# A change to a kernel

A Trainium2 kernel in raw Bass. Each change is traced through the code before it is run; then its result is given, and at the end why.

## The inputs

The reference program's inputs, by name, type and shape:

~~~text
L0_attn_a_x: float32 [16, 512, 256]
L0_attn_a_wq: float32 [256, 256]
L0_attn_a_bq: float32 [256]
L0_attn_a_wk: float32 [256, 256]
L0_attn_a_bk: float32 [256]
L0_attn_a_wv: float32 [256, 256]
L0_attn_a_bv: float32 [256]
L0_attn_a_wo: float32 [256, 256]
L0_attn_a_bo: float32 [256]
L0_attn_b_wq: float32 [256, 256]
L0_attn_b_bq: float32 [256]
L0_attn_b_wk: float32 [256, 256]
L0_attn_b_bk: float32 [256]
L0_attn_b_wv: float32 [256, 256]
L0_attn_b_bv: float32 [256]
L0_attn_b_wo: float32 [256, 256]
L0_attn_b_bo: float32 [256]
L0_attn_b_pw1: float32 [3, 128, 256]
L0_attn_b_pb1: float32 [3, 128]
L0_attn_b_pw2: float32 [3, 16, 128]
L0_attn_b_pb2: float32 [3, 16]
L0_attn_b_sw1: float32 [128, 256]
L0_attn_b_sb1: float32 [128]
L0_attn_b_sw2: float32 [3, 128]
L0_attn_b_sb2: float32 [3]
L0_ffn_Wg: float32 [256, 16]
L0_ffn_w1: float32 [16, 256, 1024]
L0_ffn_w2: float32 [16, 1024, 256]
~~~

## The kernel

This version passes the check below. Parts that the changes do not touch are left out, as marked.

~~~python
from contextlib import ExitStack
import concourse.bass as bass
from concourse import mybir
F32 = mybir.dt.float32
BF16 = mybir.dt.bfloat16
U32 = mybir.dt.uint32
ALU = mybir.AluOpType
ACT = mybir.ActivationFunctionType
AX = mybir.AxisListType
P = 128
BATCH, SEQ, D = 16, 512, 256
HEADS, HD = 16, 16
N_TOK = BATCH * SEQ
TILES = N_TOK // P
DC = D // P
EPS = 1e-5
def wait(eng, sem, value):
    if not isinstance(value, int) or value > 0:
        eng.wait_ge(sem, value)
# ... lines 20 to 58 left out
CH = 8
CHUNKS = TILES // CH
def ln_stats(nc, ch, bn, mean, tmp, done):
    half = lambda i: bn[:, :, i]
    ch.mark(nc.vector.tensor_tensor(mean[:, :], half(1), half(4), ALU.add))
    ch.mark(nc.vector.tensor_tensor(tmp[:, 0, :], half(2), half(5), ALU.add))
    ch.then(nc.vector.tensor_tensor(tmp[:, 1, :], half(1), half(4), ALU.subtract))
    ch.mark(nc.vector.tensor_scalar(mean[:, :], mean[:, :], 0.5, None, ALU.mult))
# ... lines 67 to 69 left out
def split3(nc, ch, rest, part, done):
    for i in range(3):
# ... lines 72 to 74 left out
        else:
            ch.then(copy)
            ch.then(nc.vector.tensor_tensor(rest[:, 1 - i % 2, :], rest[:, i % 2, :], part[:, i, :], ALU.subtract))
# ... lines 78 to 88 left out
BT = SEQ // P
# ... lines 90 to 98 left out
def stage_a(nc, x, wq, bq, wk, bk, wv, bv, wo, bo, tab, wg, tok, rows, out, taken, spare):
# ... lines 100 to 102 left out
    with Stage(nc, "a") as st:
# ... lines 104 to 138 left out
        before = sb("before", [P, P], BF16)
# ... lines 140 to 166 left out
        (w_in, b_in, col_in, tab_in, const, wt_ps, wt_ok, bsplit, bias_in, zeroed, filled,
         var1, sd1, sh1, xs1_ok, xt_ps, xt_ok, k_ps, k_ok, v_ps, v_ok, q_ps, first_ok, row_ok, prod_ok,
         s_ps, e_in, e_out, piece_ok, max_ps, m0_ok, e0_out, part_ok, sum_ps, p_ok,
         pb_ps, pv_dve, pv_act, ctx_ok, c0_ok, o_ps, x1_ok, var2, sd2, sh2, xs2_ok, xt2_ps, xt2_ok,
         lg_ps, ex_in, ex_out, hot_ok, cum_ps, seen_ok, placed, routed, scattered, dch, ach, pch) = [sem(n) for n in (
             "w_in b_in col_in tab_in const wt_ps wt_ok bsplit bias_in zeroed filled "
             "var1 sd1 sh1 xs1_ok xt_ps xt_ok k_ps k_ok v_ps v_ok q_ps first_ok row_ok prod_ok "
             "s_ps e_in e_out piece_ok max_ps m0_ok e0_out part_ok sum_ps p_ok "
             "pb_ps pv_dve pv_act ctx_ok c0_ok o_ps x1_ok var2 sd2 sh2 xs2_ok xt2_ps xt2_ok "
             "lg_ps ex_in ex_out hot_ok cum_ps seen_ok placed routed scattered dve_chain act_chain pool_chain").split()]
# ... lines 177 to 183 left out
        def window(a, lo, dims):
            return bass.AP(tensor=a.tensor, offset=a.offset + lo, ap=[list(a.ap[0])] + dims)
# ... lines 186 to 201 left out
        def _(pool):
            ch = Chain(pool, pch)
# ... lines 204 to 218 left out
            def sums(b, c):
                pool.wait_ge(pv_act, 4 * b + 2 * c + 2)
                wait(pool, o_ps, 2 * b)
# ... lines 222 to 225 left out
            def scatter(b):
                best, rden, idx, place, valid, at, miss = routing(b)
# ... lines 228 to 230 left out
                ch.then(pool.tensor_scalar(at, idx, float(CAP), None, ALU.mult))
                ch.then(pool.tensor_tensor(at, at, place, ALU.add))
                ch.mark(pool.tensor_tensor(pay[:, tile_of(b), GATE], rden, valid, ALU.mult))
                ch.mark(pool.tensor_copy(pay[:, tile_of(b), NUM], num))
                ch.then(pool.tensor_scalar(miss, at, -float(N_TOK), None, ALU.add))
                ch.then(pool.tensor_tensor(miss, miss, num, ALU.subtract))
                ch.then(pool.tensor_tensor(at, miss, valid, ALU.mult))
                ch.then(pool.tensor_scalar(at, at, float(N_TOK), None, ALU.add))
                ch.then(pool.tensor_tensor(at, at, num, ALU.add))
                pool.tensor_copy(slot[:, tile_of(b)], at).then_inc(routed, 1)
# ... lines 241 to 243 left out
                for t in range(BT * b, BT * b + BT):
                    pool.indirect_dma_start(rows[:, :], bass.IndirectOffsetOnAxis(ap=slot[:, t:t + 1], axis=0), pay[:, t, :], None).then_inc(scattered, 16)
# ... lines 246 to 254 left out
        def _(act):
# ... lines 256 to 267 left out
            def normalise1(b):
                act.wait_ge(sh1, b + 1)
                wait(act, xt_ps, b)
                for t in range(BT):
                    last = A(xs1[:, t, :], pay[:, BT * b + t, 0:D], ACT.Identity, scale=ln1[:, 1, t:t + 1], bias=ln1[:, 2, t:t + 1])
                last.then_inc(xs1_ok, 1)
            def turned1(b):
                act.wait_ge(xt_ps, b + 1)
                nc.scalar.copy(xT[:, :, :], p_w[:, :, :]).then_inc(xt_ok, 1)
            def keys(b, c):
                wait(act, prod_ok, 2 * b)
                act.wait_ge(k_ps, 2 * b + DC - c)
                A(kT[:, c, REACH:REACH + SEQ], p_w[:, c, :], ACT.Identity, bias=bcol[:, c:c + 1]).then_inc(k_ok, 1)
            def values(b):
                wait(act, pv_dve, 4 * (b - 1))
                for c in range(DC):
                    act.wait_ge(v_ps, 2 * b + DC - c)
                    A(vT[:, b % 2, c, REACH:REACH + SEQ], p_w[:, c, :], ACT.Identity, bias=bcol[:, DC + c:DC + c + 1],
                      accum_out=vsum[:, b % 2, c:c + 1]).then_inc(v_ok, 1)
            def first_keys(b, c):
                wait(act, s_ps, b)
# ... lines 289 to 291 left out
                A(prod[:, c, OFF, :], p_w[:, c, :], ACT.Copy, scale=kT[:, c, REACH:REACH + 1]).then_inc(first_ok, 1)
            def first_queries(b):
                ch.settle()
                for c in range(DC):
                    last = A(prod[:, c, OFF + 1, :], kT[:, c, REACH:REACH + SEQ], ACT.Copy, scale=q0[:, c:c + 1])
                last.then_inc(row_ok, 1)
            def broad(b, f):
# ... lines 299 to 301 left out
                for s, scale in ((S_FIRST, vT[:, b % 2, c, REACH:REACH + 1]), (S_MEAN, vsum[:, b % 2, c:c + 1])):
                    last = A(by_piece(pv[:, c, s, :])[:, :, u, :], p_b[:, :, s * PT:(s + 1) * PT], ACT.Copy, scale=scale)
# ... lines 304 to 307 left out
            def exponentials0(b):
                act.wait_ge(m0_ok, b + 1)
                A(e0[:, :], s7[:, OFF + 1, :], ACT.Exp, bias=rw[:, 3:4]).then_inc(e0_out, 1)
# ... lines 311 to 313 left out
            def normalise2(b):
                act.wait_ge(sh2, b + 1)
                wait(act, xt2_ps, b)
                for t in range(BT):
                    row = pay[:, BT * b + t, :]
                    last = A(xs2[:, t, :], row[:, 0:D], ACT.Identity, scale=row[:, RSTD:RSTD + 1], bias=shift2[:, t:t + 1])
# ... lines 320 to 328 left out
            for i in range(4):
                act.wait_ge(wt_ps, i + 1)
                A(wT[:, :, i * D:(i + 1) * D], p_b[:, i, :].rearrange("p (c n) -> p c n", c=DC), ACT.Copy, scale=0.25 if i == 0 else 1.0).then_inc(wt_ok, 1)
# ... lines 332 to 373 left out
        def _(dve):
            ch = Chain(dve, dch)
# ... lines 376 to 393 left out
            def products(b, c):
                dve.wait_ge(first_ok, 2 * b + c + 1)
                wait(dve, s_ps, b)
                V.tensor_tensor(prod[:, c, 0:OFF, :], p_w[:, c, :].unsqueeze(1).to_broadcast([P, OFF, SEQ]),
                                window(kT[:, c, :], 0, [[1, OFF], [1, SEQ]]), ALU.mult).then_inc(prod_ok, 1)
            def context(b, f):
# ... lines 400 to 402 left out
                wait(dve, ctx_ok, 2 * (b - 1) + c + 1)
# ... lines 404 to 413 left out
            def scores(b):
# ... lines 415 to 421 left out
                V.tensor_tensor(e6[:, :, :], s7[:, 0:OFF + 1, :], each(den), ALU.subtract).then_inc(e_in, 1)
# ... lines 423 to 457 left out
            def choose(b):
                best, rden, idx, place, valid, at, miss = routing(b)
                dve.wait_ge(lg_ps, b + 1)
                wait(dve, routed, b - 1)
                lg = by_tile(p_o[:, 0:BT * EXPERTS])
                ch.then(V.tensor_reduce(one(best), lg, AX.X, ALU.max))
                V.tensor_tensor(ex[:, :, :], lg, by_tok(best), ALU.subtract).then_inc(ex_in, 1)
# ... lines 465 to 470 left out
            def settle_places(b):
                best, rden, idx, place, valid, at, miss = routing(b)
# ... lines 473 to 535 left out
            ch.then(V.tensor_tensor(spare[:, 0, :, :], spare[:, 0, :, :], spare[:, 1, :, :], ALU.subtract))
        @block.tensor
        def _(pe):
# ... lines 539 to 545 left out
            def turned1(b):
                pe.wait_ge(xs1_ok, b + 1)
                wait(pe, prod_ok, 2 * b)
                turn(xs1, xt_ps)
            def turned2(b):
# ... lines 551 to 555 left out
                else:
                    wait(pe, xt2_ok, b)
                turn(xs2, xt2_ps)
            def project(at, c):
                for d in range(DC):
                    last = mm(p_w[:, c, :], wT[:, d, at + c * P:at + (c + 1) * P], xT[:, d, :], start=d == 0, stop=d == DC - 1)
                return last
            def keys(b, c):
                pe.wait_ge(xt_ok, b + 1)
                wait(pe, xt2_ok, b - 3)
# ... lines 566 to 574 left out
            def scores(b, c):
                if c == 0:
                    pe.wait_ge(row_ok, b + 1)
                    wait(pe, p_ok, b)
# ... lines 579 to 593 left out
            def broad(b, f):
                c, u = phases[f]
                pe.wait_ge(p_ok, b + 1)
                wait(pe, pv_act, 4 * b + f)
                for j in range(JG):
                    at = slice(32 * j, 32 * j + 32)
                    last = mm(p_b[:, j, :], sel_p[at, f * P:(f + 1) * P], pT[at, :, :].rearrange("p o t -> p (o t)"), start=True, stop=True)
                last.then_inc(pb_ps, 1)
            def answers_(b, i):
                if i == 0:
                    pe.wait_ge(c0_ok, b + 1)
                    wait(pe, hot_ok, b - 1)
                wait(pe, x1_ok, 2 * b + i)
# ... lines 607 to 613 left out
            def logits(b):
                pe.wait_ge(xt2_ok, b + 1)
                wait(pe, placed, b)
# ... lines 617 to 684 left out
def attention_tables(np):
    token = np.arange(SEQ)
    bias = lambda diff: (np.exp(np.float32(-0.5) * (diff / np.float32(2.0)) ** 2)
# ... lines 688 to 701 left out
    for o in range(OFF):
        j = i + o - REACH
        band[:, o, :] = np.where((j >= 0) & (j < SEQ), bias(i - j), np.float32(-1e9))
    band[:, OFF, :] = np.where(i > REACH, bias(i), np.float32(-1e9))
    band[:, OFF + 1, :] = bias(i)
    return np.concatenate([a.reshape(P, -1) for a in (sel_s, sel_p, same_head, piece_of, band)], 1).astype(np.float32)
def stage_experts(nc, name, w1, w2, rows, out, taken, spare, skip):
# ... lines 709 to 711 left out
    with Stage(nc, name) as st:
# ... lines 713 to 726 left out
        (const, xq_ok, xet_ps, xet_act, xet_dve, h_ps, h_act, h_dve, y_ps, y_ok, ye_free, go, dch, pch) = [sem(n) for n in (
            "const xq_ok xet_ps xet_act xet_dve h_ps h_act h_dve y_ps y_ok ye_free go dve_chain pool_chain").split()]
        w_in, xe_in, x_out = [[sem(f"{n}{k}") for k in range(2)] for n in ("w_in", "xe_in", "x_out")]
# ... lines 730 to 732 left out
        def _(sp):
            def weights_in(e, par):
                sp.dma_start(w1_s[:, par, :, :].unsqueeze(1), w1_v[bass.ds(e, 1)].rearrange("e p c f -> p e c f")).then_inc(w_in[par], 16)
                sp.dma_start(w2_s[:, par, :, :].unsqueeze(1), w2_v[bass.ds(e, 1)].rearrange("e p j n -> p e j n")).then_inc(w_in[par], 16)
            def tokens_in(e, par):
                sp.dma_start(xe[:, par, :, :].rearrange("p a n -> p (a n)").unsqueeze(1), rows_v[bass.ds(e, 1)].rearrange("e p n -> p e n")).then_inc(xe_in[par], 16)
# ... lines 739 to 742 left out
            with sp.Fori(0, EXPERTS // 2 - 1) as g:
                for par in range(2):
# ... lines 745 to 747 left out
                    sp.wait_ge(x_out[par], 16 * ET * (g + 1))
                    sp.sem_inc(ye_free, 1)
            for par in range(2):
                sp.wait_ge(x_out[par], 16 * ET * EXPERTS // 2)
        @block.gpsimd
        def _(pool):
            ch = Chain(pool, pch)
# ... lines 755 to 757 left out
            def put(e, par):
                for c in range(ET):
                    pool.wait_ge(y_ok, ET * e + c + 1 + YB)
                    pool.sem_inc(go, 1)
                    at = bass.IndirectOffsetOnAxis(ap=dest[:, par, c:c + 1], axis=0)
                    if skip:
                        dma = pool.indirect_dma_start(out[:, :], at, ye[:, par, c, :], None, bounds_check=N_TOK - 1, oob_is_err=False)
                    else:
                        dma = pool.indirect_dma_start(out[:, :], at, ye[:, par, c, :], None)
                    dma.then_inc(x_out[par], 16)
# ... lines 768 to 781 left out
        def _(dve):
            ch = Chain(dve, dch)
# ... lines 784 to 787 left out
            def enter_expert(e, par, half):
                dve.wait_ge(xe_in[par], 16 * half + 16)
                wait(dve, xet_ps, e)
                for c in range(ET):
                    V.tensor_scalar(xq[:, c, :], xe[:, par, c, 0:D], xe[:, par, c, MEAN:MEAN + 1], xe[:, par, c, RSTD:RSTD + 1],
                                    ALU.subtract, ALU.mult).then_inc(xq_ok, 1)
# ... lines 794 to 802 left out
            def answers_(e, par, half):
                dve.wait_ge(ye_free, e + 1)
                ch.then(V.tensor_tensor(place_t[:, :], xe[:, par, :, NUM], flat(taken[:, bass.ds(e, 1), :]), ALU.mult))
                ch.then(V.tensor_tensor(dest[:, par, :], place_t[:, :], flat(spare[:, 0, bass.ds(e, 1), :]), ALU.add))
# ... lines 807 to 827 left out
        def _(pe):
# ... lines 829 to 836 left out
            def hidden(e, par, half):
# ... lines 838 to 840 left out
                for j in range(FC):
                    wait(pe, (h_act, h_dve)[j % 2], FC // 2 * e + j // 2)
# ... lines 843 to 867 left out
def stage_moe(nc, name, x, wg, w1, w2, tok, rows, out, zero_rows, skip):
# ... lines 869 to 873 left out
    with Stage(nc, name) as st:
        sb, ps, sem = st.sb, st.ps, st.sem
        ident = sb("ident", [P, P])
        before = sb("before", [P, P], BF16)
# ... lines 878 to 913 left out
        (const, tab_in, varok, sdok, shift_ok, normed, xt_ps, xt_ok, lg_ps, ex_in, ex_out, hot_ok, cum_ps, seen_ok,
         routed, zeroed, filled, scattered, xq_ok, xet_ps, xet_act, xet_dve, h_ps, h_act, h_dve, y_ps, y_ok, ye_free, go, dch, pch) = [sem(n) for n in (
             "const tab_in varok sdok shift_ok normed xt_ps xt_ok lg_ps ex_in ex_out hot_ok cum_ps seen_ok "
             "routed zeroed filled scattered xq_ok xet_ps xet_act xet_dve h_ps h_act h_dve y_ps y_ok ye_free go dve_chain pool_chain ").split()]
        loaded, w_in, xe_in, x_out = [[sem(f"{n}{k}") for k in range(2)] for n in (
            "loaded", "w_in", "xe_in", "x_out")]
        YB = 2
        block = st.ctx.enter_context(nc.Block())
        chunk = lambda c: bass.ds(c * CT, CT)
        @block.sync
        def _(sp):
# ... lines 925 to 929 left out
            def weights_in(e, par):
                sp.dma_start(w1_s[:, par, :, :].unsqueeze(1), w1_v[bass.ds(e, 1)].rearrange("e p c f -> p e c f")).then_inc(w_in[par], 16)
                sp.dma_start(w2_s[:, par, :, :].unsqueeze(1), w2_v[bass.ds(e, 1)].rearrange("e p j n -> p e j n")).then_inc(w_in[par], 16)
            def tokens_in(e, par):
                sp.dma_start(xe[:, par, :, :].rearrange("p a n -> p (a n)").unsqueeze(1), rows_v[bass.ds(e, 1)].rearrange("e p n -> p e n")).then_inc(xe_in[par], 16)
# ... lines 935 to 947 left out
            with sp.Fori(0, EXPERTS // 2 - 1) as g:
                for par in range(2):
# ... lines 950 to 952 left out
                    sp.wait_ge(x_out[par], 16 * ET * (g + 1))
                    sp.sem_inc(ye_free, 1)
            for par in range(2):
                sp.wait_ge(x_out[par], 16 * ET * EXPERTS // 2)
        @block.gpsimd
        def _(pool):
            ch = Chain(pool, pch)
# ... lines 960 to 971 left out
            for t in range(TILES):
                pool.wait_ge(routed, t // CT + 2)
                pool.indirect_dma_start(rows[:, :], bass.IndirectOffsetOnAxis(ap=slot[:, t:t + 1], axis=0), pay[:, t, :], None).then_inc(scattered, 16)
            pool.wait_ge(filled, 16 * RC)
            def put(e, par):
                for c in range(ET):
                    pool.wait_ge(y_ok, ET * e + c + 1 + YB)
                    pool.sem_inc(go, 1)
                    at = bass.IndirectOffsetOnAxis(ap=dest[:, par, c:c + 1], axis=0)
                    if skip:
                        dma = pool.indirect_dma_start(out[:, :], at, ye[:, par, c, :], None, bounds_check=N_TOK - 1, oob_is_err=False)
                    else:
                        dma = pool.indirect_dma_start(out[:, :], at, ye[:, par, c, :], None)
                    dma.then_inc(x_out[par], 16)
# ... lines 986 to 989 left out
        def _(act):
# ... lines 991 to 997 left out
            def turned(c):
                for h in range(HT):
                    act.wait_ge(xt_ps, HT * c + h + 1)
                    wait(act, lg_ps, HT * c + h - 1)
                    nc.scalar.copy(xT[:, h, :, :], p_x[:, h, :, :]).then_inc(xt_ok, 1)
            def normalise(c, par):
                act.wait_ge(shift_ok, c + 1)
                wait(act, xt_ps, HT * (c - 1))
                for t in range(CT):
                    row = lambda at, n=1: pay[:, bass.ds(c * CT + t, 1), at:at + n].rearrange("p a n -> p (a n)")
                    nc.scalar.activation(xs[:, par, t, :], row(0, D), ACT.Identity, scale=row(RSTD), bias=shift[:, par, t:t + 1]).then_inc(normed, 1)
# ... lines 1009 to 1011 left out
            def enter(c, par):
                deviation(c, par)
                normalise(c, par)
# ... lines 1015 to 1038 left out
        def _(dve):
            ch = Chain(dve, dch)
# ... lines 1041 to 1043 left out
            best, rden, idx, place, valid, at, miss = (route[:, i, :] for i in range(7))
# ... lines 1045 to 1047 left out
            def stats(c, par, half):
                dve.wait_ge(loaded[par], 16 * half + 16)
                for t in range(CT):
                    ch.mark(V.bn_stats(bn[:, t, :], flat(pay[:, bass.ds(c * CT + t, 1), 0:D])))
# ... lines 1052 to 1057 left out
            def choose(c, par):
# ... lines 1059 to 1061 left out
                V.tensor_tensor(ex[:, par, :, :], lg, by_tok(best), ALU.subtract).then_inc(ex_in, 1)
# ... lines 1063 to 1068 left out
            def settle_places(c, par):
# ... lines 1070 to 1078 left out
                num = toks[:, bass.ds(c * CT, CT)]
                ch.mark(V.tensor_scalar(valid, place, float(CAP), None, ALU.is_lt))
                ch.then(V.scalar_tensor_tensor(at, idx, float(CAP), place, ALU.mult, ALU.add))
                ch.mark(V.tensor_tensor(pay[:, chunk(c), GATE], rden, valid, ALU.mult))
                ch.mark(V.tensor_copy(pay[:, chunk(c), NUM], num))
                ch.then(V.scalar_tensor_tensor(miss, at, -float(N_TOK), num, ALU.add, ALU.subtract))
                ch.then(V.tensor_tensor(at, miss, valid, ALU.mult))
                V.scalar_tensor_tensor(slot[:, chunk(c)], at, float(N_TOK), num, ALU.add, ALU.add).then_inc(routed, 1)
# ... lines 1087 to 1116 left out
            ch.then(V.tensor_tensor(spare[:, 0, :, :], spare[:, 0, :, :], spare[:, 1, :, :], ALU.subtract))
            def enter_expert(e, par, half):
                dve.wait_ge(xe_in[par], 16 * half + 16)
                wait(dve, xet_ps, e)
                for c in range(ET):
                    V.tensor_scalar(xq[:, c, :], xe[:, par, c, 0:D], xe[:, par, c, MEAN:MEAN + 1], xe[:, par, c, RSTD:RSTD + 1],
                                    ALU.subtract, ALU.mult).then_inc(xq_ok, 1)
# ... lines 1124 to 1132 left out
            def answers_(e, par, half):
                dve.wait_ge(ye_free, e + 1)
                ch.then(V.tensor_tensor(place_t[:, :], xe[:, par, :, NUM], flat(taken[:, bass.ds(e, 1), :]), ALU.mult))
                ch.then(V.tensor_tensor(dest[:, par, :], place_t[:, :], flat(spare[:, 0, bass.ds(e, 1), :]), ALU.add))
# ... lines 1137 to 1157 left out
        def _(pe):
            mm = nc.tensor.matmul
            pe.wait_ge(const, 3)
            def turned(c, par):
                for h in range(HT):
                    pe.wait_ge(normed, CT * c + (h + 1) * CT // HT)
                    wait(pe, xt_ok, HT * (c - 1) + h + 1)
# ... lines 1165 to 1167 left out
                    last.then_inc(xt_ps, 1)
# ... lines 1169 to 1211 left out
            def hidden(e, par, half):
# ... lines 1213 to 1215 left out
                for j in range(FC):
                    wait(pe, (h_act, h_dve)[j % 2], FC // 2 * e + j // 2)
# ... lines 1218 to 1276 left out
def stage_b(nc, x, wq, bq, wk, bk, wv, bv, wo, bo, pw1, pb1, pw2, pb2, sw1, sb1, sw2, sb2, parts, out):
# ... lines 1278 to 1281 left out
    with Stage(nc, "b") as st:
# ... lines 1283 to 1289 left out
        after = sb("after", [P, P])
# ... lines 1291 to 1297 left out
        xb = sb("xb", [P, BT, D])
        xr = sb("xr", [P, BT, D])
        stg = sb("stg", [P, BT, D])
# ... lines 1301 to 1325 left out
        mean = sb("mean", [P, TILES])
        rstd = sb("rstd", [P, TILES])
        tmp = qf[:, 0, 0:2 * TILES].rearrange("p (a n) -> p a n", a=2)
        f32 = lambda a: a.rearrange("p h n -> p (h n)").bitcast(F32)
        wn = f32(qs[:, 0, :, :])[:, 0:8 * D].rearrange("p (w o n) -> p w o n", w=4, o=DC)
        hn = f32(qs[:, 0, :, :])[:, 8 * D:12 * D].rearrange("p (w n) -> p w n", w=4)
        hT_ = f32(qs[:, 1, :, :])[:, 0:8 * P].rearrange("p (w c n) -> p w c n", w=4, c=DC)
        pool_ = f32(qs[:, 1, :, :])[:, 8 * P:]
        take = lambda lo, n, parts_=P: pool_[0:parts_, lo:lo + n]
        sel = take(0, 31)
        hb = take(32, 4)
        w2n = take(64, P, POL * HEADS)
        s2n = take(192, P, POL)
        w2T = take(320, POL * HEADS + POL)
        xm = take(384, D, BATCH)
        xmT = take(640, DC * BATCH).rearrange("p (c b) -> p c b", c=DC)
        hid = take(680, 4 * BATCH).rearrange("p (w b) -> p w b", w=4)
        b2 = take(760, POL * HEADS + POL, BATCH)
        gl = take(820, POL * HEADS, BATCH).rearrange("p (a h) -> p a h", a=POL)
        pl = take(880, POL, BATCH)
        gs = take(890, 8, BATCH)
        gate = take(900, HEADS, BATCH)
        gch = take(920, D, BATCH)
        gdiag = take(1180, BATCH * HEADS, BATCH).rearrange("p (b h) -> p b h", b=BATCH)
        p_s = ps("p_s", [P, 3, 512])
        p_t = ps("p_t", [P, 3, 512])
        p_p = ps("p_p", [P, 2, 512])
        loaded = [sem(f"loaded{c}") for c in range(XC)]
# ... lines 1354 to 1365 stand in the diff
        H3 = 3 * HEADS
        H2 = 2 * HEADS
        SH = HEADS // 2
        BACK = (p_s[:, 0, :], p_s[:, 1, :], p_s[:, 2, :], p_t[:, 2, :])
        QK = (p_t[:, 0, :], p_t[:, 1, :], p_s[:, 0, :], p_s[:, 1, :])
        SUF = (p_s[:, 2, :], p_t[:, 2, :], p_t[:, 0, :], p_t[:, 1, :])
        def steps(step):
            step(0, 0, proj=True, s=False, t=False, fin=False)
            step(1, 1, proj=True, s=True, t=False, fin=False)
            step(2, 0, proj=True, s=True, t=True, fin=False)
            for k in range(3, BATCH):
                step(k, k % 2)
            step(BATCH, 0, proj=False)
            step(BATCH + 1, 1, proj=False, s=False)
            step(BATCH + 2, 0, proj=False, s=False, t=False)
        @block.sync
        def _(sp):
            for c in range(CHUNKS):
                if c >= XC:
                    sp.wait_ge(mean_used, c - XC + 1)
                sp.dma_start(xc[:, c % XC, :, :], x_v[:, c * CH:(c + 1) * CH, :]).then_inc(loaded[c % XC], 16)
            sp.dma_start(xb[:, :, :], x_v[:, 0:BT, :]).then_inc(xb_in, 16)
            sp.wait_ge(bsplit, 1)
            sp.wait_ge(const, 6)
            for i in range(3):
                sp.dma_start(bias3[i:i + 1, :], bpart[0:1, i, :]).then_inc(bias_in, 16)
            def step(k, par, proj=True, s=True, t=True, fin=True):
                if proj and k < BATCH - 1:
                    sp.wait_ge(staged, BT * (k + 1))
                    sp.dma_start(xb[:, :, :], x_v[:, bass.ds(BT * (k + 1), BT), :]).then_inc(xb_in, 16)
                if t:
                    sp.wait_ge(mt_ok, k - 1)
                    for i in range(3):
                        sp.dma_start(qs[KR + i:KR + i + 1, par, :, :].rearrange("a h (i n) -> a (h i) n", n=P),
                                     mT[i % 2 * 64:i % 2 * 64 + 64, i // 2, :]).then_inc(m_in, 16)
                if fin:
                    sp.dma_start(xr[:, :, :], x_v[:, bass.ds(BT * (k - 3), BT), :]).then_inc(xr_in, 16)
                if proj:
                    sp.wait_ge(q_parts, k + 1)
                    sp.dma_start(w_view[par], qp[:, :, :, :].rearrange("p i j n -> p (i j) n")).then_inc(parts_out, 16)
                if fin:
                    sp.wait_ge(o_ev, BT * (k - 2))
                    sp.dma_start(o_v[:, bass.ds(BT * (k - 3), BT), :], xr[:, :, :]).then_inc(x_out, 16)
                if proj:
                    sp.wait_ge(parts_out, 16 * k + 16)
# ... lines 1411 to 1417 left out
                if fin:
                    sp.wait_ge(x_out, 16 * (k - 2))
                    sp.sem_inc(out_seen, 1)
            sp.wait_ge(free_ok, 1)
            for par in range(2):
                sp.dma_start(ks[KR:KM, par, :, :].rearrange("p h (i n) -> p (h i) n", n=P), ones_b[0:3, :].unsqueeze(1).to_broadcast([3, HEADS * BT, P])).then_inc(ones_in, 16)
            steps(step)
            sp.wait_ge(x_out, 16 * BATCH)
        @block.gpsimd
        def _(pool):
            ch = Chain(pool, pch)
# ... lines 1429 to 1444 left out
            def step(k, par, proj=True, s=True, t=True, fin=True):
                if s:
                    pool.wait_ge(v_ev, BT * k)
                    if t:
                        wait(pool, vg_ok, HG * (k - 2))
                        wait(pool, suf_ps, BT * (k - 2))
                    pool.tensor_tensor(va[:, 1 - par, :, :, 0:HD], vw[:, :, :].rearrange("p t (h c) -> p t h c", c=HD),
                                       bvb[:, :].rearrange("p (h c) -> p h c", c=HD).unsqueeze(1).to_broadcast([P, BT, HEADS, HD]), ALU.add).then_inc(va_ok, 1)
                if proj:
                    pool.wait_ge(qk_hi, k + 1)
                    ch.then(pool.tensor_tensor(flat(qp[:, 1, :, :]), flat(qf[:, :, :]), flat(qp[:, 0, :, :]), ALU.subtract))
                    ch.then(pool.tensor_tensor(flat(qf[:, :, :]), flat(qf[:, :, :]), flat(qp[:, 0, :, :]), ALU.subtract))
                    pool.tensor_tensor(flat(qp[:, 2, :, :]), flat(qf[:, :, :]), flat(qp[:, 1, :, :]), ALU.subtract).then_inc(q_parts, 1)
                if t:
                    for j in range(HG):
                        pool.wait_ge(va_ok, k - 1)
                        pool.wait_ge(pv_ps, HG * (k - 2) + j + 1)
                        pool.tensor_copy(vg[:, :, :, 0:VW], va[:, par, :, bass.ds(GH * j, GH), :]).then_inc(vg_ok, 1)
                    pool.wait_ge(suf_ev, BT * (k - 1))
                    pool.wait_ge(w_exp, k - 1)
                    pool.tensor_tensor(suf[:, :, :, :], suf[:, :, :, :], wm[:, :, :].rearrange("p h i -> p i h").unsqueeze(3).to_broadcast([P, BT, HEADS, VW]), ALU.mult).then_inc(sw_ok, 1)
                if s:
# ... lines 1467 to 1470 left out
                    pool.tensor_tensor(vs[:, 0, :, :], va[:, 1 - par, 1, :, :], vs[:, 1, :, :], ALU.add).then_inc(vs_ok, 1)
            steps(step)
        @block.scalar
        def _(act):
# ... lines 1475 to 1482 left out
            with nc.allow_non_contiguous_dma(reason="a few hundred biases to their partitions"):
                for i, b in enumerate((bq, bk)):
                    act.dma_start(bcol[:, 2 * i:2 * i + 2], b.rearrange("(c p) -> p c", p=P)).then_inc(g_in, 16)
                act.dma_start(hb[:, 0:1], sb1.rearrange("(p a) -> p a", a=1)).then_inc(g_in, 16)
                act.dma_start(hb[:, 1:4], pb1.rearrange("a p -> p a")).then_inc(g_in, 16)
            act.dma_start(b2[:, 0:POL * HEADS], pb2.rearrange("(u a) h -> u (a h)", u=1).to_broadcast([BATCH, POL * HEADS])).then_inc(g_in, 16)
            act.dma_start(b2[:, POL * HEADS:], sb2.rearrange("(u a) -> u a", u=1).to_broadcast([BATCH, POL])).then_inc(g_in, 16)
            for c in range(CHUNKS):
                act.wait_ge(varok, c + 1)
                nc.scalar.activation(rstd[:, c * CH:(c + 1) * CH], tmp[:, 0, c * CH:(c + 1) * CH], ACT.Sqrt).then_inc(sdok, 1)
            for i in range(4):
                act.wait_ge(wt_ps, i + 1)
                nc.scalar.copy(wT[:, :, i * D:(i + 1) * D], (p_s[:, i, :] if i < 3 else p_t[:, 0, :]).rearrange("p (c n) -> p c n", c=DC)).then_inc(wt_ok, 1)
            for i in range(2):
                act.wait_ge(wt_ps, 5 + i)
                nc.scalar.copy(hT_[:, 2 * i:2 * i + 2, :, :], p_t[:, 1 + i, :].rearrange("p (w c n) -> p w c n", w=2, c=DC)).then_inc(wt_ok, 1)
            act.wait_ge(wt_ps, 7)
            nc.scalar.copy(w2T, p_p[:, 0, 0:POL * HEADS + POL]).then_inc(wt_ok, 1)
            act.wait_ge(mlp_ps, 2)
            act.wait_ge(g_in, 112)
            for i in range(4):
                nc.scalar.activation(hid[:, i, :], p_t[:, 0, i * BATCH:(i + 1) * BATCH], ACT.Gelu, bias=hb[:, i:i + 1]).then_inc(gelu, 1)
            act.wait_ge(e_in, 1)
            nc.scalar.activation(gl, gl, ACT.Exp).then_inc(e_out, 1)
# ... lines 1507 to 1512 stand in the diff
                    wait(act, m_in, 48 * (k - 2))
                    nc.scalar.copy(mT[:, :, :], p_p[:, 1, 0:P].bitcast(BF16).rearrange("p (a n) -> p a n", a=2)).then_inc(mt_ok, 1)
# ... lines 1515 to 1520 stand in the diff
                if fin:
                    act.wait_ge(ct_ps, k - 2)
                    nc.scalar.copy(xT[:, :, :], p_s[:, 0:2, :]).then_inc(ct_ok, 1)
                if t:
                    wait(act, back_ev, BT * (k - 2))
                    for i in range(BT):
                        act.wait_ge(suf_ps, BT * (k - 2) + i + 1)
                        nc.scalar.copy(suf[:, i, :, :].rearrange("p h c -> p (h c)"), SUF[i][:, 0:HEADS * VW]).then_inc(suf_ev, 1)
                    act.wait_ge(w_ready, k - 1)
                    nc.scalar.activation(wm[:, :, :], wm[:, :, :], ACT.Exp).then_inc(w_exp, 1)
                if t:
                    for j in range(HG):
                        group = HG * (k - 2) + j
                        for g in range(GH):
                            if g == 0:
                                act.wait_ge(pv_ps, group + 1)
                            for m, (lo, hi) in enumerate(((0, 512), (512, WIDTH))):
                                act.wait_ge(t_ps, 2 * (GH * group + g) + m + 1)
                                nc.scalar.activation(pt[:, g, lo:hi], p_t[:, :, :].rearrange("p a n -> p (a n)")[:, lo:hi], ACT.Exp).then_inc(exp_ev, 1)
            steps(step)
        @block.vector
        def _(dve):
            ch = Chain(dve, dch)
            V = nc.vector
            def stats(c):
                dve.wait_ge(loaded[c % XC], 16 * (c // XC) + 16)
                for t in range(CH):
                    ch.mark(V.bn_stats(bn[:, t, :], xc[:, c % XC, t, :]))
                ch.settle()
                of = slice(c * CH, (c + 1) * CH)
                ln_stats(nc, ch, bn, mean[:, of], tmp[:, :, of], varok)
                dve.wait_ge(varok, c + 1)
            stats(0)
            for c in range(CHUNKS):
                if c + 1 < CHUNKS:
                    stats(c + 1)
                dve.wait_ge(sdok, c + 1)
                of = rstd[:, c * CH:(c + 1) * CH]
                ch.then(V.reciprocal(of, of))
                for t in range(CH):
                    at = c * CH + t
# ... lines 1562 to 1567 stand in the diff
            V.tensor_copy(flat(xmT), p_p[:, 1, 0:DC * BATCH]).then_inc(mlp_ok, 1)
            dve.wait_ge(gate_ps, 1)
            dve.wait_ge(g_in, 112)
            ch.mark(V.tensor_tensor(flat(gl), p_p[0:BATCH, 0, 0:POL * HEADS], b2[:, 0:POL * HEADS], ALU.add))
            ch.then(V.tensor_tensor(pl, p_p[0:BATCH, 0, POL * HEADS:POL * HEADS + POL], b2[:, POL * HEADS:], ALU.add))
            ch.mark(V.tensor_reduce(gs[:, 0:POL].unsqueeze(2), gl, AX.X, ALU.max))
            ch.then(V.tensor_reduce(gs[:, POL:POL + 1], pl, AX.X, ALU.max))
            ch.mark(V.tensor_tensor(gl, gl, gs[:, 0:POL].unsqueeze(2).to_broadcast([BATCH, POL, HEADS]), ALU.subtract))
            V.tensor_scalar(pl, pl, gs[:, POL:POL + 1], None, ALU.subtract).then_inc(e_in, 1)
            dve.wait_ge(e_out, 2)
            ch.mark(V.tensor_reduce(gs[:, 0:POL].unsqueeze(2), gl, AX.X, ALU.add))
            ch.then(V.tensor_reduce(gs[:, POL:POL + 1], pl, AX.X, ALU.add))
            ch.then(V.reciprocal(gs[:, 0:POL + 1], gs[:, 0:POL + 1]))
            ch.then(V.tensor_scalar(pl, pl, gs[:, POL:POL + 1], None, ALU.mult))
            ch.then(V.tensor_tensor(gs[:, 0:POL], gs[:, 0:POL], pl, ALU.mult))
            ch.then(V.tensor_scalar(gate, gl[:, 0, :], gs[:, 0:1], None, ALU.mult))
            for i in range(1, POL):
                ch.then(V.scalar_tensor_tensor(gate, gl[:, i, :], gs[:, i:i + 1], gate, ALU.mult, ALU.add))
            ch.then(V.tensor_scalar(gch.rearrange("p (h c) -> p h c", c=HD), gate.unsqueeze(2).to_broadcast([BATCH, HEADS, HD]), 0.25, None, ALU.mult))
            ch.then(V.tensor_scalar(gate, gate, -1e9, None, ALU.mult))
            V.tensor_tensor(gdiag, ident[0:BATCH, 0:BATCH].unsqueeze(2).to_broadcast([BATCH, BATCH, HEADS]),
                            gate.unsqueeze(1).to_broadcast([BATCH, BATCH, HEADS]), ALU.mult).then_inc(gate_ok, 1)
            dve.wait_ge(gate_ps, 2)
            ch.mark(V.tensor_copy(flat(gq[:, :, :]), p_p[:, 1, 0:DC * BATCH]))
            ch.settle()
# ... lines 1593 to 1595 left out
            def step(k, par, proj=True, s=True, t=True, fin=True):
                if fin:
                    dve.wait_ge(sw_ok, k - 2)
                    for i in range(BT):
                        dve.wait_ge(back_ps, BT * (k - 3) + i + 1)
                        V.tensor_tensor(ob[:, i, :, :], BACK[i].rearrange("p (h c) -> p h c", c=GW)[:, :, 0:VW], suf[:, i, :, :], ALU.add).then_inc(back_ev, 1)
                    dve.wait_ge(back_ev, BT * (k - 2))
                    ch.then(V.reciprocal(rd[:, :, :].unsqueeze(3), ob[:, :, :, HD:VW]))
                    V.tensor_tensor(cx[:, :, :].rearrange("p i (h c) -> p i h c", c=HD), ob[:, :, :, 0:HD],
                                    rd[:, :, :].unsqueeze(3).to_broadcast([P, BT, HEADS, HD]), ALU.mult).then_inc(ctx_ok, 1)
                if proj:
                    wait(dve, q_parts, k)
                    for j in range(4):
                        dve.wait_ge(qk_ps, 4 * k + j + 1)
                        src = QK[j]
                        if j < 2:
                            V.tensor_scalar(qf[:, j, :], src, bcol[:, j:j + 1], gq[:, j, bass.ds(k, 1)], ALU.add, ALU.mult).then_inc(qk_ev, 1)
                        else:
                            V.tensor_scalar(qf[:, j, :], src, bcol[:, j:j + 1], None, ALU.add).then_inc(qk_ev, 1)
                if t:
                    wait(dve, sw_ok, k - 2)
                    V.tensor_tensor(wm[:, :, :], mneg[:, par, :, :], ng[:, bass.ds(k - 2, 1), :].rearrange("p a h -> p h a").to_broadcast([P, HEADS, BT]), ALU.add).then_inc(w_ready, 1)
                if proj:
                    wait(dve, va_ok, k)
                    for i in range(BT):
                        dve.wait_ge(v_ps, BT * k + i + 1)
                        V.tensor_copy(vw[:, i, :], p_p[:, i % 2, 0:D]).then_inc(v_ev, 1)
                if fin:
                    dve.wait_ge(xr_in, 16 * (k - 2))
                    for i in range(BT):
# ... lines 1626 to 1633 stand in the diff
                for j in range(HG):
                    if s:
                        for h in range(GH * j + min(j, 1), min(GH * j + GH + 1, HEADS)):
                            maxima(k, par, h)
                    if t and j < HG - 1:
                        sums_out(j)
                if s:
                    dve.wait_ge(smax, H3 * k + 3)
                    wait(dve, mt_ps, k - 1)
                    m = mneg[:, 1 - par, :, :].rearrange("p h i -> p (h i)")
                    ch.then(V.tensor_copy(mpart[:, 0, :], m))
                    ch.then(V.tensor_tensor(mrest[:, 0, :], m, mpart[:, 0, :], ALU.subtract))
                    ch.then(V.tensor_copy(mpart[:, 1, :], mrest[:, 0, :]))
                    ch.then(V.tensor_tensor(mrest[:, 1, :], mrest[:, 0, :], mpart[:, 1, :], ALU.subtract))
# ... lines 1648 to 1658 stand in the diff
                spot = {3: 0, 2: 512, 0: 896, 1: 1024}
                def red(i, src):
                    n = (i + 1) * P
                    return V.tensor_tensor_reduce(junk[:, h % 2, spot[i]:spot[i] + n], src, mask_s[:, SEQ - n:], -1.0, -MASKED, ALU.add, ALU.min, to(i))
                wait(dve, smax, first)
                dve.wait_ge(s_ps, first + 1)
                red(3, p_s[:, 0, :]).then_inc(smax, 1)
                dve.wait_ge(s_ps, first + 2)
                red(2, p_s[:, 1, 0:384])
# ... lines 1668 to 1674 stand in the diff
            mm = nc.tensor.matmul
            tr = nc.tensor.transpose
            pe.wait_ge(const, 6)
            pe.wait_ge(w_in, 128)
            for i in range(4):
                dst = p_s[:, i, :] if i < 3 else p_t[:, 0, :]
                for c in range(DC):
                    for o in range(DC):
                        last = tr(dst[:, c * D + o * P:c * D + (o + 1) * P], wn[:, i, o, c * P:(c + 1) * P], ident[:, :])
                last.then_inc(wt_ps, 1)
            for i in range(2):
                for w in range(2):
                    for c in range(DC):
                        last = tr(p_t[:, 1 + i, (2 * w + c) * P:(2 * w + c + 1) * P], hn[:, 2 * i + w, c * P:(c + 1) * P], ident[:, :])
                last.then_inc(wt_ps, 1)
            tr(p_p[:, 0, 0:POL * HEADS], w2n, ident[0:POL * HEADS, 0:POL * HEADS])
            tr(p_p[:, 0, POL * HEADS:POL * HEADS + POL], s2n, ident[0:POL, 0:POL]).then_inc(wt_ps, 1)
            for b in range(BATCH):
                pe.wait_ge(normed, BT * (b + 1))
                for i in range(BT):
                    last = mm(p_p[0:BATCH, 1, 0:D], sel[:, 15 - b:31 - b], xc[:, b // 2 % XC, BT * (b % 2) + i, :], start=b + i == 0, stop=b == BATCH - 1 and i == BT - 1)
                if b % 2:
                    last.then_inc(mean_used, 1)
            pe.wait_ge(mean_ok, 1)
            for c in range(DC):
# ... lines 1700 to 1718 left out
            pe.sem_inc(ot_ok, 1)
            def step(k, par, proj=True, s=True, t=True, fin=True):
                half = k // 2
                if t:
                    pe.wait_ge(m_ok, k - 1)
                    pe.wait_ge(v_ev, BT * k if proj else BT * min(k, BATCH))
                    for i in range(2):
                        last = tr(p_p[:, 1, i * P // 2:(i + 1) * P // 2].bitcast(BF16), mpart[:, 2 * i:2 * i + 2, :].rearrange("p a n -> p (a n)"), ident_b[:, :])
                    last.then_inc(mt_ps, 1)
                if s or t:
                    pe.wait_ge(smax, H3 * (k - 1) + 3 if proj else H3 * (min(k, BATCH + 1) - 1) + 3)
                if t or fin:
                    pe.wait_ge(exp_ev, H2 * (k - 2) + 2 if proj else H2 * (min(k, BATCH + 2) - 2) + 2)
                if proj:
                    pe.wait_ge(staged, BT * k + BT)
                    for c in range(DC):
                        for i in range(BT):
                            last = tr(p_t[:, c, i * P:(i + 1) * P], stg[:, i, c * P:(c + 1) * P], ident[:, :])
                    last.then_inc(xt_ps, 1)
                if fin:
                    pe.wait_ge(ot_ok, HG * (k - 2) + 1)
                    for i in range(BT):
                        for j in range(HG):
                            last = tr(BACK[i][:, j * P:(j + 1) * P], oT[:, j, i * P:(i + 1) * P], ident[:, :])
                        last.then_inc(back_ps, 1)
                if proj:
                    pe.wait_ge(xt_ok, k + 1)
                    for j in range(4):
                        if fin and j >= 2:
                            pe.wait_ge(back_ev, BT * (k - 3) + j - 1)
                        for c in range(DC):
                            last = mm(QK[j], wT[:, c, j * P:(j + 1) * P], xT[:, c, :], start=c == 0, stop=c == DC - 1)
                        last.then_inc(qk_ps, 1)
                    if t:
                        pe.wait_ge(mt_ok, k - 1)
                    for i in range(BT):
                        if i >= 2:
                            pe.wait_ge(v_ev, BT * k + i - 1)
                        for c in range(DC):
                            last = mm(p_p[:, i % 2, 0:D], xT[:, c, i * P:(i + 1) * P], wT[:, c, 2 * D:3 * D], start=c == 0, stop=c == DC - 1)
                        last.then_inc(v_ps, 1)
                if fin:
                    pe.wait_ge(ctx_ok, k - 2)
                    if proj:
                        pe.wait_ge(qk_ev, 4 * k + 4)
                    pe.wait_ge(back_ev, BT * (k - 2))
                    for c in range(DC):
                        for i in range(BT):
                            last = tr(p_s[:, c, i * P:(i + 1) * P], cx[:, i, c * P:(c + 1) * P], ident[:, :])
                    last.then_inc(ct_ps, 1)
                if t:
                    pe.wait_ge(vs_ok, k - 1)
                    for i in range(BT):
                        if fin and i < 2:
                            pe.wait_ge(back_ev, BT * (k - 3) + 3 + i)
                        if proj and i >= 2:
                            pe.wait_ge(qk_ev, 4 * k + i - 1)
                        val = lambda j: va[:, par, j, :, :].rearrange("p h c -> p (h c)")
                        dst = SUF[i][:, 0:HEADS * VW]
                        last = mm(dst, after[:, :], val(i), start=True, stop=i == BT - 1)
                        if i < BT - 1:
                            behind = vs[:, i, :, :].rearrange("p h c -> p (h c)") if i < 2 else val(BT - 1)
                            last = mm(dst, ones[:, :], behind, start=False, stop=True)
                        last.then_inc(suf_ps, 1)
                if fin:
                    if proj:
                        pe.wait_ge(v_ev, BT * k + BT)
# ... lines 1786 to 1798 left out
                if t:
                    pe.wait_ge(ones_in, 32)
                    pe.wait_ge(m_in, 48 * (k - 1))
                    wait(pe, suf_ev, BT * (k - 1))
                    if proj:
# ... lines 1804 to 1808 left out
                pe.sem_inc(heads_on, 1)
# ... lines 1810 to 1819 left out
            def scores(k, par, h):
                n = 3 * (HEADS * (k - 1) + h)
                query = lambda i: qs[0:KR, 1 - par, bass.ds(h, 1), i * P:(i + 1) * P].rearrange("p a n -> p (a n)")
                keys = lambda i: ks[0:KR, 1 - par, bass.ds(h, 1), 0:(i + 1) * P].rearrange("p a n -> p (a n)")
# ... lines 1824 to 1829 left out
            def weights(k, par, h):
                n = 2 * (HEADS * (k - 2) + h)
                key = lambda j: ks[0:KM, par, bass.ds(h, 1), j * P:(j + 1) * P].rearrange("p a n -> p (a n)")
                queries = lambda j: qs[0:KM, par, bass.ds(h, 1), j * P:SEQ].rearrange("p a n -> p (a n)")
# ... lines 1834 to 1839 left out
            def sums(k, par, j):
                group = HG * (k - 2) + j
                if j == 0:
                    wait(pe, o_ev, BT * (k - 2))
                    pe.wait_ge(v_ev, BT * min(k + 1, BATCH))
                    pe.wait_ge(mt_ok, k - 1)
                pe.wait_ge(vg_ok, group + 1)
                pe.wait_ge(ot_ok, group + 1)
# ... lines 1848 to 1889 left out
~~~

## The check

Each version is built for the chip and then run in the instruction-level simulator with its race detector on. The run must end, and the outputs must be finite and agree with the reference within bounds. A version can fail by a data race, a semaphore race, a deadlock, NaN or inf, wrong values, a read of memory that it has not written, or a refusal by the build. The simulator fills memory that was never written with NaN and refuses most reads of bytes that still belong to an earlier tile.

## Change 1, to the kernel above

~~~diff
--- before.py
+++ after.py
@@ -1354,12 +1354,12 @@
         names = ("const w_in b_in g_in varok sdok normed wt_ps wt_ok bsplit bias_in mean_ok mlp_ps mlp_ok "
                  "gate_ps gate_ok gelu e_in e_out free_ok staged xt_ps xt_ok qk_ps qk_ev qk_hi q_parts v_ps v_ev va_ok "
                  "suf_ps suf_ev ct_ps ct_ok ctx_ok o_ps o_ev s_ps smax t_ps exp_ev pv_ps m_ok mt_ps mt_ok "
-                 "m_in parts_out xr_in x_out w_ready w_exp ones_in mean_used xb_in back_ps back_ev sw_ok vg_ok ot_ok heads_on out_seen vs_ok dch pch").split()
+                 "m_in parts_out xr_in x_out w_ready w_exp ones_in mean_used xb_in back_ps back_ev sw_ok vg_ok ot_ok heads_on out_seen vs_ok shifts dch pch").split()
         S_ = {n: sem(n) for n in names}
         (const, w_in, b_in, g_in, varok, sdok, normed, wt_ps, wt_ok, bsplit, bias_in, mean_ok, mlp_ps, mlp_ok,
          gate_ps, gate_ok, gelu, e_in, e_out, free_ok, staged, xt_ps, xt_ok, qk_ps, qk_ev, qk_hi, q_parts, v_ps, v_ev, va_ok,
          suf_ps, suf_ev, ct_ps, ct_ok, ctx_ok, o_ps, o_ev, s_ps, smax, t_ps, exp_ev, pv_ps, m_ok, mt_ps, mt_ok,
-         m_in, parts_out, xr_in, x_out, w_ready, w_exp, ones_in, mean_used, xb_in, back_ps, back_ev, sw_ok, vg_ok, ot_ok, heads_on, out_seen, vs_ok, dch, pch) = [S_[n] for n in names]
+         m_in, parts_out, xr_in, x_out, w_ready, w_exp, ones_in, mean_used, xb_in, back_ps, back_ev, sw_ok, vg_ok, ot_ok, heads_on, out_seen, vs_ok, shifts, dch, pch) = [S_[n] for n in names]
         stacked = [[sem(f"stacked{par}_{g}") for g in range(2)] for par in range(2)]
         block = st.ctx.enter_context(nc.Block())
         flat = lambda a: a.rearrange("p a n -> p (a n)")
@@ -1507,6 +1507,14 @@
             nc.scalar.activation(pl, pl, ACT.Exp).then_inc(e_out, 1)
             act.wait_ge(free_ok, 1)
             act.sem_inc(exp_ev, 2)
+            def normalise(k):
+                act.wait_ge(xb_in, 16 * k + 16)
+                wait(act, xt_ps, k)
+                for i in range(BT):
+                    at = BT * k + i
+                    nc.scalar.activation(stg[:, i, :], xb[:, i, :], ACT.Identity, scale=rstd[:, at:at + 1], bias=mean[:, at:at + 1]).then_inc(staged, 1)
+            act.wait_ge(shifts, 1)
+            normalise(0)
             def step(k, par, proj=True, s=True, t=True, fin=True):
                 if t:
                     act.wait_ge(mt_ps, k - 1)
@@ -1515,6 +1523,8 @@
                 if proj:
                     act.wait_ge(xt_ps, k + 1)
                     nc.scalar.copy(xT[:, :, :], p_t[:, 0:2, :]).then_inc(xt_ok, 1)
+                    if k < BATCH - 1:
+                        normalise(k + 1)
                     act.wait_ge(qk_ev, 4 * k + 4)
                     wait(act, parts_out, 16 * k)
                     nc.scalar.copy(flat(qp[:, 0, :, :]), flat(qf[:, :, :])).then_inc(qk_hi, 1)
@@ -1562,6 +1572,7 @@
                     V.tensor_scalar(xc[:, c % XC, t, :], xc[:, c % XC, t, :], mean[:, at:at + 1], rstd[:, at:at + 1], ALU.subtract, ALU.mult).then_inc(normed, 1)
             dve.wait_ge(b_in, 16)
             split3(nc, ch, brow, bpart, bsplit)
+            V.scalar_tensor_tensor(mean[:, :], mean[:, :], -1.0, rstd[:, :], ALU.mult, ALU.mult).then_inc(shifts, 1)
             dve.wait_ge(mean_used, CHUNKS)
             V.tensor_copy(xm, p_p[0:BATCH, 1, 0:D]).then_inc(mean_ok, 1)
             dve.wait_ge(mlp_ps, 1)
@@ -1626,8 +1637,6 @@
                         dve.wait_ge(o_ps, BT * (k - 3) + i + 1)
                         x_t = xr[:, i, :]
                         V.tensor_tensor(x_t, p_p[:, i % 2, 0:D], x_t, ALU.add).then_inc(o_ev, 1)
-                if proj and k < BATCH - 1:
-                    normalise(k + 1)
                 def sums_out(j):
                     dve.wait_ge(pv_ps, HG * (k - 2) + j + 2)
                     V.tensor_copy(flat(oT[:, bass.ds(j, 1), :]), p_p[:, 0, :]).then_inc(ot_ok, 1)
@@ -1648,11 +1657,6 @@
                     V.tensor_copy(mpart[:, 2, :], mrest[:, 1, :]).then_inc(m_ok, 1)
                 if t:
                     sums_out(HG - 1)
-            def normalise(k):
-                dve.wait_ge(xb_in, 16 * k + 16)
-                wait(dve, xt_ps, k)
-                for i in range(BT):
-                    V.tensor_scalar(stg[:, i, :], xb[:, i, :], mean[:, bass.ds(BT * k + i, 1)], rstd[:, bass.ds(BT * k + i, 1)], ALU.subtract, ALU.mult).then_inc(staged, 1)
             def maxima(k, par, h):
                 first = 3 * (HEADS * (k - 1) + h)
                 to = lambda i: mneg[:, 1 - par, bass.ds(h, 1), i]
@@ -1668,7 +1672,6 @@
                 red(0, p_s[:, 1, 384:512]).then_inc(smax, 1)
                 dve.wait_ge(s_ps, first + 3)
                 red(1, p_s[:, 2, 0:256]).then_inc(smax, 1)
-            normalise(0)
             steps(step)
         @block.tensor
         def _(pe):
~~~

### Trace

1. The diff, in order.
   - Semaphore lists: `shifts` is added in the name string and at the same place in the unpacked tuple, before `dch pch`.
   - ACT preamble: a `normalise(k)` reads `xb`, `rstd`, `mean`, writes `stg`, increments `staged`. `act.wait_ge(shifts, 1)` and `normalise(0)` run before the steps.
   - ACT step: `normalise(k + 1)` goes between the `xT` copy and the `qk_ev` wait.
   - DVE preamble: a `scalar_tensor_tensor` overwrites `mean` with -mean*rstd and increments `shifts`.
   - DVE: the call in the step, the definition and the initial `normalise(0)` go. Their waits on `xb_in` and `xt_ps` go with them.

2. Names and semaphore totals. Counting both lists gives 65 entries each, with `shifts` in the same position, so no name shifts onto another semaphore. Adding the four `stacked` and the `loaded` ones stays far below the 256 that the Trainium skill's overview gives. The new `normalise` is defined before its first call and `k` is a Python int in `steps`, so `at = BT * k + i` is a plain slice; the last is 4*15+3 = 63, inside `TILES` = 64. Closed.

3. Operands. `stg`, `xb`, `mean`, `rstd` are SBUF tiles. `scale=rstd[:, at:at + 1]` and `bias=mean[:, at:at + 1]` are [128,1] per-partition operands. The Trainium skill's ScalarE page says ACTIVATE computes func(scale * in + bias), both allowed as pointers. The DVE op has `mean`, scalar -1.0 and `rstd`, all [128,64], elementwise in place. Legal.

4. Values. Does the sign come out right? (mean * -1.0) * rstd = -mean*rstd, then x*rstd - mean*rstd = (x - mean)*rstd, the former formula. The rounding differs only at fp32 level. `rstd` at this point is the reciprocal of the Sqrt, since the loop over all chunks is over. Closed.

5. Overwriting `mean`: who still needs the old value? Earlier readers are the `normed` `tensor_scalar`s, all before it on DVE. `split3(nc, ch, brow, bpart, bsplit)` stands between, and its `ch.then` steps wait on completions of DVE ops issued after those readers. DVE's queue is strict FIFO by the TensorE page, so the readers precede these. The old later reader was DVE's `normalise`, now removed; ACT's version wants the new value. No other printed line of the step uses `mean`; DVE lines 1593 to 1595 are left out and nothing printed points there. For reading, `mean` was finished under `dve.wait_ge(varok, c + 1)` and `rstd` under `ch.then(V.reciprocal(of, of))`. The VectorE page warns that a same-engine read after write needs a semaphore; both have one. No unordered access here.

6. ACT reading `mean` and `rstd`. ACT passes `shifts` >= 1 only after the DVE op completed. That op came after every reciprocal was waited for. Nothing writes either tile again. Closed by `act.wait_ge(shifts, 1)`.

7. `xb`, by hand. Trip 0: SP loads tiles 0 to 3, `xb_in` = 16; ACT waits 16*0+16 = 16. Four activations bring `staged` to 4. SP step 0 waits `staged` >= 4, reloads, `xb_in` = 32; ACT `normalise(1)` waits 32. Middle, k = 7: `normalise(8)` waits 144, SP step 7 waits `staged` >= 32, which `normalise(7)` completed. Last: k = 14 stages batch 15, `xb_in` 256, `staged` 64; SP's guard `k < BATCH - 1` matches ACT's. The reload always follows completed reads because `staged` rides on the activations.

8. `stg`. Writing batch k+1 needs PE's transposes of batch k done: `wait(act, xt_ps, k + 1)`, already passed by `act.wait_ge(xt_ps, k + 1)` in the same step; the increment is on the last transpose and PE finishes in order. PE reads under `pe.wait_ge(staged, BT * k + BT)`. One engine increments `staged`, so no mixed increments. Both directions hold.

9. Deadlock at start. ACT waits `free_ok`, then `shifts`, then `xb_in` 16. `shifts` comes from DVE before `mean_used`, `gate_ps` and the rest, depending only on `b_in`, `sdok` and chunk loads; ACT served its Sqrts earlier. SP issues the first `xb` load before its own `bsplit` wait, so that is available. SP reaches step 0 after `free_ok`, which ACT needed as well. No cycle.

10. Deadlock in a middle step. Does `normalise(k + 1)` block on an SP that is waiting for ACT's later work? SP must finish step k-1, then issue the `xb` load at the head of step k, whose only wait is `staged` >= 4(k+1), already met by the previous ACT step. For k = 7, SP's step 6 waits `mt_ok` 5 (ACT step 6), `q_parts` 7 (`qk_hi` of ACT step 6), `o_ev` 16 (DVE step 6) and its own DMAs. ACT in step 7 first waits `mt_ps` 6, which PE issues after `m_ok` 6, incremented by DVE at the end of step 6 after its `o_ev` ops. PE's transposes of step 7 also followed `exp_ev` 32*5+2, all the exponentials of step 6. So everything printed that SP's step 6 needs exists before ACT reaches the new wait. SP lines 1411 to 1417 (the `stacked` loads) are left out; their earlier-step producers are done by the same argument. For k = 0 the load is at the head of SP step 0, before its wait on `q_parts` 1. For k = 1, SP step 0 needs `q_parts` 1, from Pool after `qk_hi` of ACT step 0. No cycle found.

11. Consumers behind the insertion. `xt_ok` is incremented before `normalise`, so PE projects and DVE raises `qk_ev` while ACT normalises; `qk_hi` only comes later. PE's next `staged` wait is met in the same ACT step.

12. The waits DVE lost. `xt_ps` k+1 is implied by `qk_ps` 4k+4, incremented by PE after those transposes. `xb_in` guarded only `xb`. Other DVE writes keep their own: `xr` under `xr_in`, `qf` under `q_parts`, `vw` under `va_ok`, `mpart` under `mt_ps`, `oT` under `pv_ps`. `p_p` and `p_t` are not touched by the moved work, which reads SBUF alone, so no PSUM pairing changes.

13. No printed line leads to a failure. The riskiest access is ACT's use of the overwritten `mean` beside the new stall on `xb_in`; `shifts` closes the former and SP's early `xb` load the latter. The forecast is a pass, with small doubt left for unseen SP lines.

Verdict before the run: it passes the check (chance of passing: 88 in 100).

### Result

The version failed with a data race.

~~~text
PsumBankConflict: PSUM bank conflict (core 0): PE WRITE(b_p_p) and the earlier DVE READ(b_p_p) both use PSUM bank 6, partitions 0-31, and nothing orders them: the earlier instruction is DVE instruction #1647 and engine PE is only synchronized with DVE instructions through #1646.
Prior Instruction I-10089 : DVE TensorCopy wait:S[b_v_ps]>=3 out=[dt.float32@b_vw_set+512:[[1024, 128], [1, 256]]] in=[dt.float32@b_p_p_set:[[1024, 128], [1, 256]]]  update:S[b_v_ev]++1
Current Instruction I-13278 :  PE Matmult out=[dt.float32@b_p_p_set:[[1024, 128], [1, 256]]] in=[dt.float32@b_wT_set+512:[[2048, 128], [1, 256]], dt.float32@b_xT_set:[[1024, 128], [1, 128]]] start_tensor_calc=True stop_tensor_calc=False tile_size=(128, 128) tile_position=(0, 0) 
~~~

## Trying a fix

The prior instruction, waiting `v_ps` >= 3 and writing `b_vw` at +512, is DVE's copy of batch 0, i=2, out of `p_p[:, 0, 0:D]`. The current PE Matmult, with `xT` at offset 0 and start set, is batch 1, i=0, into that bank. In step 0 PE waits at most for `v_ev` 2, which is #1646. Step 1 has `t=False`, so the `v_ev` >= BT * k wait is skipped. Formerly `staged` 8 came from DVE's `normalise(1)`, queued behind all four copies; the added ACT `normalise(k + 1)` raises it without them. The i=3 copy and bank 7 have the same gap. A repair must order each V matmul after the copy two before it. Extending the loop's own wait to i=0 and i=1 guards both banks where they are rewritten.

~~~diff
--- before.py
+++ after.py
@@ -1756,6 +1756,5 @@
                         pe.wait_ge(mt_ok, k - 1)
                     for i in range(BT):
-                        if i >= 2:
-                            pe.wait_ge(v_ev, BT * k + i - 1)
+                        wait(pe, v_ev, BT * k + i - 1)
                         for c in range(DC):
                             last = mm(p_p[:, i % 2, 0:D], xT[:, c, i * P:(i + 1) * P], wT[:, c, 2 * D:3 * D], start=c == 0, stop=c == DC - 1)
~~~

In step 1 the waits become `v_ev` 3, 4, 5, 6, so each bank is read before it is rewritten; in step 0 `wait` skips -1 and 0. The copies awaited need only earlier matmuls, so no cycle arises. From step 2 on `m_ok` and `v_ev` already restore the order that `staged` gave. Step 0's bank reads of `QK` are covered by `v_ev` 2. The remaining doubt is an ordering through `staged` in left-out lines. Chance of passing: 88 in 100.

The patched version passed the check.

The run confirms the cure in the simulator; the patched version was not run on a chip. In step 1 each V matmul now waits for the copy that last read its bank, and ACT keeps the normalising. From step 2 on the two new waits are already met. By the printed code a step-top `v_ev` wait freed from `if t` would serve too; it was not run. The forecast's "need only earlier matmuls" is false: in step 1, `v_ev` 5 and 6 also need Pool's `va_ok` 1.

## Why change 1 failed

A PE write and another engine's read of the same PSUM bank and 32-partition quadrant must be ordered; here the write has to come after the read. The Trainium skill's PSUM page says that hardware does not arbitrate such a meeting and that a colliding read mostly gets wrong data, so on a chip the copy could read wrong values (not run). Before the change, the place of `normalise(k + 1)` in DVE's queue gave that order in step 1.

The trace in hindsight. Step 12 went wrong: "the moved work, which reads SBUF alone, so no PSUM pairing changes". It asked which waits DVE lost, but not what else PE's wait on `staged` had been ordering. Step 8 likewise used `pe.wait_ge(staged, BT * k + BT)` for `stg` alone; what it says of `stg` holds. Step 13's "No printed line leads to a failure" is false: the lines that decide this fault are printed, and the riskiest access was not `mean` but PE's reuse of `p_p`.

Running PE's V loop with `step(1, 1, proj=True, s=True, t=False, fin=False)` would have shown no `v_ev` wait for i = 0 or 1. Steps 7 and 10 traced k = 7, where the `if t` wait covers it, and used k = 0 and 1 only for `xb` and SP.

To carry over. When an increment moves to another engine, list everything the old engine did before it, and for each waiter check which buffer or PSUM reuse that history alone ordered. Do this in the warm-up trips too, where guards such as `if t` switch off the steady-state waits.
